# Moving the output tail into the last pipeline steps, and reordering the tensor engine's expert, projection and feature-transpose work

A Trainium2 kernel in raw Bass, reviewed for correctness before it was run.

## The reference

~~~python
import numpy as np
import jax
import jax.numpy as jnp
def _softmax(x, axis=-1):
    return jax.nn.softmax(x, axis=axis)
def _gelu(x):
    return jax.nn.gelu(x, approximate=True)
def _silu(x):
    return jax.nn.silu(x)
def _sigmoid(x):
    return jax.nn.sigmoid(x)
def _layernorm(x, axis=-1, eps=1e-05):
    m = jnp.mean(x, axis=axis, keepdims=True)
    v = jnp.var(x, axis=axis, keepdims=True)
    return (x - m) / jnp.sqrt(v + eps)
def _scatter_add(tgt, idx, src, axis=0):
    return tgt.at[idx].add(src)
def _segment_sum(src, seg, n):
    return jax.ops.segment_sum(src, seg, n)
kernel_name = 'mk_prb_d1_jaxref_r8_dde385'
def setup_inputs(seed: int=0):
    np.random.seed(seed)
    _w = jnp.asarray
    def _L0_attn_setup():
        import jax, jax.numpy as jnp
        import numpy as np
        N, L, D, A, F, B = (4, 512, 128, 128, 512, 8)
        EPS_LN = 1e-06
        EPS_Z = 1e-06
        def _layernorm(x, scale, bias):
            m = jnp.mean(x, axis=-1, keepdims=True)
            v = jnp.mean(jnp.square(x - m), axis=-1, keepdims=True)
            return (x - m) * jax.lax.rsqrt(v + EPS_LN) * scale + bias
        def _block(x, p):
            Wq, bq, Wk, bk, Wv, bv, Wo, bo, ln1_s, ln1_b, Wf1, bf1, Wf2, bf2, ln2_s, ln2_b = p
            residual = x
            q = jnp.einsum('nld,da->nla', x, Wq) + bq
            k = jnp.einsum('nld,da->nla', x, Wk) + bk
            v = jnp.einsum('nld,da->nla', x, Wv) + bv
            Q = jax.nn.elu(q) + 1.0
            K = jax.nn.elu(k) + 1.0
            KV = jnp.einsum('nsh,nsh->nh', K, v)
            Ksum = jnp.sum(K, axis=1)
            Z = 1.0 / (Q * Ksum[:, None, :] + EPS_Z)
            V = Q * KV[:, None, :] * Z
            attn = jax.nn.gelu(jnp.einsum('nla,ad->nld', V, Wo) + bo)
            x = _layernorm(attn + residual, ln1_s, ln1_b)
            residual = x
            h = jax.nn.gelu(jnp.einsum('nld,df->nlf', x, Wf1) + bf1)
            ff = jax.nn.gelu(jnp.einsum('nlf,fd->nld', h, Wf2) + bf2)
            x = _layernorm(ff + residual, ln2_s, ln2_b)
            return (x, None)
        key = jax.random.key(seed)
        ks = jax.random.split(key, 10)
        s = 0.02
        x = jax.random.normal(ks[0], (N, L, D), dtype=jnp.float32)
        Wq = jax.random.normal(ks[1], (B, D, A), dtype=jnp.float32) * s
        Wk = jax.random.normal(ks[2], (B, D, A), dtype=jnp.float32) * s
        Wv = jax.random.normal(ks[3], (B, D, A), dtype=jnp.float32) * s
        Wo = jax.random.normal(ks[4], (B, A, D), dtype=jnp.float32) * s
        Wf1 = jax.random.normal(ks[5], (B, D, F), dtype=jnp.float32) * s
        Wf2 = jax.random.normal(ks[6], (B, F, D), dtype=jnp.float32) * s
        return {'x': x, 'Wq': Wq, 'bq': jnp.zeros((B, A), jnp.float32), 'Wk': Wk, 'bk': jnp.zeros((B, A), jnp.float32), 'Wv': Wv, 'bv': jnp.zeros((B, A), jnp.float32), 'Wo': Wo, 'bo': jnp.zeros((B, D), jnp.float32), 'ln1_s': jnp.ones((B, D), jnp.float32), 'ln1_b': jnp.zeros((B, D), jnp.float32), 'Wf1': Wf1, 'bf1': jnp.zeros((B, F), jnp.float32), 'Wf2': Wf2, 'bf2': jnp.zeros((B, D), jnp.float32), 'ln2_s': jnp.ones((B, D), jnp.float32), 'ln2_b': jnp.zeros((B, D), jnp.float32)}
    _L0_attn_in = _L0_attn_setup()
    def _L0_ffn_setup():
        import jax, jax.numpy as jnp
        import numpy as np
        B, S, D, E, F = (2, 256, 128, 8, 512)
        key = jax.random.key(seed)
        ks = jax.random.split(key, 4)
        return {'hidden_states': jax.random.normal(ks[0], (B, S, D), dtype=jnp.float32), 'Wr': jax.random.normal(ks[1], (D, E), dtype=jnp.float32) * (1.0 / np.sqrt(D)), 'W1': jax.random.normal(ks[2], (E, D, F), dtype=jnp.float32) * (1.0 / np.sqrt(D)), 'b1': jnp.zeros((E, F), dtype=jnp.float32), 'W2': jax.random.normal(ks[3], (E, F, D), dtype=jnp.float32) * (1.0 / np.sqrt(F)), 'b2': jnp.zeros((E, D), dtype=jnp.float32)}
    _L0_ffn_in = _L0_ffn_setup()
    _d = {'L0_attn_x': _L0_attn_in['x'], 'L0_attn_Wq': _L0_attn_in['Wq'], 'L0_attn_bq': _L0_attn_in['bq'], 'L0_attn_Wk': _L0_attn_in['Wk'], 'L0_attn_bk': _L0_attn_in['bk'], 'L0_attn_Wv': _L0_attn_in['Wv'], 'L0_attn_bv': _L0_attn_in['bv'], 'L0_attn_Wo': _L0_attn_in['Wo'], 'L0_attn_bo': _L0_attn_in['bo'], 'L0_attn_ln1_s': _L0_attn_in['ln1_s'], 'L0_attn_ln1_b': _L0_attn_in['ln1_b'], 'L0_attn_Wf1': _L0_attn_in['Wf1'], 'L0_attn_bf1': _L0_attn_in['bf1'], 'L0_attn_Wf2': _L0_attn_in['Wf2'], 'L0_attn_bf2': _L0_attn_in['bf2'], 'L0_attn_ln2_s': _L0_attn_in['ln2_s'], 'L0_attn_ln2_b': _L0_attn_in['ln2_b'], 'L0_ffn_Wr': _L0_ffn_in['Wr'], 'L0_ffn_W1': _L0_ffn_in['W1'], 'L0_ffn_b1': _L0_ffn_in['b1'], 'L0_ffn_W2': _L0_ffn_in['W2'], 'L0_ffn_b2': _L0_ffn_in['b2']}
    _x0 = _d['L0_attn_x']
    _d['L0_attn_x'] = jax.random.normal(jax.random.fold_in(jax.random.key(seed), 1), (2, 2048, 128), dtype=_x0.dtype)
    del _x0
    return _d
def reference(L0_attn_x, L0_attn_Wq, L0_attn_bq, L0_attn_Wk, L0_attn_bk, L0_attn_Wv, L0_attn_bv, L0_attn_Wo, L0_attn_bo, L0_attn_ln1_s, L0_attn_ln1_b, L0_attn_Wf1, L0_attn_bf1, L0_attn_Wf2, L0_attn_bf2, L0_attn_ln2_s, L0_attn_ln2_b, L0_ffn_Wr, L0_ffn_W1, L0_ffn_b1, L0_ffn_W2, L0_ffn_b2):
    def _L0_attn_ref(x, Wq, bq, Wk, bk, Wv, bv, Wo, bo, ln1_s, ln1_b, Wf1, bf1, Wf2, bf2, ln2_s, ln2_b):
        import jax, jax.numpy as jnp
        import numpy as np
        N, L, D, A, F, B = (4, 512, 128, 128, 512, 8)
        EPS_LN = 1e-06
        EPS_Z = 1e-06
        def _layernorm(x, scale, bias):
            m = jnp.mean(x, axis=-1, keepdims=True)
            v = jnp.mean(jnp.square(x - m), axis=-1, keepdims=True)
            return (x - m) * jax.lax.rsqrt(v + EPS_LN) * scale + bias
        def _block(x, p):
            Wq, bq, Wk, bk, Wv, bv, Wo, bo, ln1_s, ln1_b, Wf1, bf1, Wf2, bf2, ln2_s, ln2_b = p
            residual = x
            q = jnp.einsum('nld,da->nla', x, Wq) + bq
            k = jnp.einsum('nld,da->nla', x, Wk) + bk
            v = jnp.einsum('nld,da->nla', x, Wv) + bv
            Q = jax.nn.elu(q) + 1.0
            K = jax.nn.elu(k) + 1.0
            KV = jnp.einsum('nsh,nsh->nh', K, v)
            Ksum = jnp.sum(K, axis=1)
            Z = 1.0 / (Q * Ksum[:, None, :] + EPS_Z)
            V = Q * KV[:, None, :] * Z
            attn = jax.nn.gelu(jnp.einsum('nla,ad->nld', V, Wo) + bo)
            x = _layernorm(attn + residual, ln1_s, ln1_b)
            residual = x
            h = jax.nn.gelu(jnp.einsum('nld,df->nlf', x, Wf1) + bf1)
            ff = jax.nn.gelu(jnp.einsum('nlf,fd->nld', h, Wf2) + bf2)
            x = _layernorm(ff + residual, ln2_s, ln2_b)
            return (x, None)
        params = (Wq, bq, Wk, bk, Wv, bv, Wo, bo, ln1_s, ln1_b, Wf1, bf1, Wf2, bf2, ln2_s, ln2_b)
        out, _ = jax.lax.scan(_block, x, params)
        return out
    def _L0_ffn_ref(hidden_states, Wr, W1, b1, W2, b2):
        import jax, jax.numpy as jnp
        import numpy as np
        B, S, D, E, F = (2, 256, 128, 8, 512)
        b, s, d = hidden_states.shape
        e = Wr.shape[1]
        x = hidden_states.reshape(b * s, d)
        router_logits = x @ Wr
        router_probs = jax.nn.softmax(router_logits, axis=-1)
        expert_idx = jnp.argmax(router_probs, axis=-1)
        p_max = jnp.max(router_probs, axis=-1, keepdims=True)
        def expert_mlp(w1, bb1, w2, bb2):
            h = jax.nn.gelu(x @ w1 + bb1, approximate=False)
            return h @ w2 + bb2
        outs = jax.vmap(expert_mlp)(W1, b1, W2, b2)
        onehot = jax.nn.one_hot(expert_idx, e, dtype=x.dtype)
        next_states = jnp.einsum('te,etd->td', onehot, outs)
        out = p_max * next_states
        return out.reshape(b, s, d)
    x = L0_attn_x
    xn = _layernorm(x, axis=-1)
    x = x + _L0_attn_ref(xn, L0_attn_Wq, L0_attn_bq, L0_attn_Wk, L0_attn_bk, L0_attn_Wv, L0_attn_bv, L0_attn_Wo, L0_attn_bo, L0_attn_ln1_s, L0_attn_ln1_b, L0_attn_Wf1, L0_attn_bf1, L0_attn_Wf2, L0_attn_bf2, L0_attn_ln2_s, L0_attn_ln2_b) + _L0_ffn_ref(xn, L0_ffn_Wr, L0_ffn_W1, L0_ffn_b1, L0_ffn_W2, L0_ffn_b2)
    return x
_drawn_inputs = setup_inputs
def setup_inputs(seed=0):
    import zlib
    import numpy as np
    out = dict(_drawn_inputs(seed))
    spreads = {'L0_attn_bq': (0.0, 2.0),
     'L0_attn_bk': (0.0, 2.0),
     'L0_attn_bv': (0.0, 0.472),
     'L0_attn_bo': (0.0, 0.1),
     'L0_attn_ln1_s': (1.0, 0.2),
     'L0_attn_ln1_b': (0.0, 0.1),
     'L0_attn_bf1': (0.0, 0.505),
     'L0_attn_bf2': (0.0, 0.1),
     'L0_attn_ln2_s': (1.0, 0.2),
     'L0_attn_ln2_b': (0.0, 0.1),
     'L0_ffn_b1': (0.0, 0.593),
     'L0_ffn_b2': (0.0, 0.407)}
    factors = {'L0_attn_Wq': 64.0, 'L0_attn_Wk': 8.0, 'L0_attn_Wv': 4.425, 'L0_attn_Wo': 3.111}
    for name, (base, spread) in spreads.items():
        noise = np.random.default_rng([zlib.crc32(name.encode()), seed]).standard_normal(out[name].shape)
        drawn = base * np.exp(spread * noise) if base else spread * noise
        out[name] = jnp.asarray(drawn.astype(out[name].dtype))
    for name, factor in factors.items():
        out[name] = (out[name] * factor).astype(out[name].dtype)
    return out
~~~

## The kernel before

This version passed the check below.

Parts that the change does not touch are left out, as marked.

~~~python
import concourse.bass as bass
from concourse import mybir
from contextlib import ExitStack
L, D, F, E = 8, 128, 512, 8
T, P = 4096, 128
SEQ_TILES = 4
TS = 512
TILES = T // TS
STEPS = L * TILES
TT = T // P
MT = TT + E - 1
MTP = MT + 1
FC = F // P
EPS_LN, EPS_IN, EPS_Z = 1e-6, 1e-5, 1e-6
CQ, CK, CV, CF1 = 0, D, 2 * D, 3 * D
SCOLS = 3 * D + F
CO, CF2, CP = 0, D, D + F
BQ, BK, BV, BO, S1C, B1C, BF2, S2C, B2C, BF1 = range(10)
WCOLS = CP + 9 + FC
PAIRS = MTP // 2
MCOLS = 2 * F + FC
def build(nc, x, spack, wpack, wr, mpack, b2, out):
    f32, f32r, bf16, i32, u32 = mybir.dt.float32, mybir.dt.float32r, mybir.dt.bfloat16, mybir.dt.int32, mybir.dt.uint32
    ALU, ACT, AX = mybir.AluOpType, mybir.ActivationFunctionType, mybir.AxisListType
    ctx = ExitStack()
    with ctx:
        def sb(name, shape, dt=f32):
            return ctx.enter_context(nc.sbuf_tensor(name, shape, dt))
        def sem(name):
            return ctx.enter_context(nc.semaphore(name))
        xs = nc.dram_tensor("moe_in", (MTP * P, D), f32, kind="Internal").ap()
        ys = nc.dram_tensor("moe_out", (MTP * P, D), f32, kind="Internal").ap()
# ... lines 33 to 104 left out
        B = [ctx.enter_context(nc.psum_tensor(f"bank{i}", [P, TS], f32)) for i in range(8)]
# ... lines 106 to 124 left out
        LOOP = range(2, 50)
        PSTEPS = (2, 4, 6, 8, 12, 14)
        PTURN = len(PSTEPS)
# ... lines 128 to 137 left out
        def ok(i):
            return 0 <= i < STEPS
        def pair(j):
            if j < LOOP.start:
                return None
# ... lines 143 to 153 left out
        def lay(i):
            return i // TILES % 2
        def vec(i, c):
            return w[:, lay(i), CP + c:CP + c + 1]
        def seq(i):
            return i // SEQ_TILES % 2
        def nseq(i, n):
            return n(0.25) + i // SEQ_TILES + 1
        def wait_input(eng, a, n):
            if a >= TILES:
                eng.wait_ge(xo_d[1], n(1) + a - TILES + 1)
            else:
                eng.wait_ge(xT_d, a + 1)
            if a >= 1:
                eng.wait_ge(qkv_mm, n(3) + 3 * a)
        @block.sync
        def _(eng):
            for c in range(4):
                eng.dma_start(x0[:, 8 * c:8 * c + 8, :],
                              x[c * 1024:(c + 1) * 1024, :].rearrange("(a p) d -> p a d", p=P)).then_inc(in_x[c], 16)
            eng.dma_start(wrs[:, :], wr).then_inc(in_r, 16)
            eng.dma_start(wst[:, :], spack[0, :, :]).then_inc(in_s, 16)
            for m in range(2):
                eng.dma_start(w[:, m, :], wpack[m, :, :]).then_inc(in_w[m], 16)
            eng.wait_ge(consts, 1)
            xz = xs.rearrange("(p a) d -> p (a d)", p=P)
            for c in range(MTP * D // TS):
                eng.dma_start(xz[:, c * TS:(c + 1) * TS], zero).then_inc(zeroed, 16)
            def split_weights(m):
                eng.wait_ge(wl_d, m)
                eng.dma_start(wst[:, :], spack[bass.ds(m, 1), :, :].rearrange("l p c -> p (l c)")).then_inc(in_s, 16)
            def load_experts(row):
                for i in range(2):
                    ex = eng.value_load(exi[0:1, bass.ds(row + i, 1)], min_val=0, max_val=E - 1)
                    eng.dma_start(wm[:, i, :], mpack[bass.ds(ex, 1), :, :].rearrange("e p c -> p (e c)")).then_inc(m_w[i], 16)
                    eng.dma_start(b2r[0:1, i, :], b2[bass.ds(ex, 1), :]).then_inc(m_w[i], 16)
                    eng.dma_start(mx[:, i, :], xs[bass.ds((row + i) * P, P), :]).then_inc(m_w[i], 16)
            def step(j, n):
                if j == 1:
# ... lines 193 to 198 left out
                if (j + 7) % TILES == 0 and (j + 7) // TILES < L:
                    m = (j + 7) // TILES
                    if m >= 2:
                        eng.wait_ge(xo_d[1], n(1) + j - 1)
                        eng.dma_start(w[:, m % 2, :], wpack[bass.ds(n(0.125) + m, 1), :, :].rearrange("l p c -> p (l c)")).then_inc(in_w[m % 2], 16)
                p = pair(j)
                if p is not None:
                    eng.wait_ge(m_f2, n(PTURN / 16) + p + 1)
                    if p + 1 < PAIRS:
                        load_experts(n(PTURN / 16) * 2 + 2 * (p + 1))
                    eng.wait_ge(m_y, n(PTURN / 16) + p + 1)
                    eng.dma_start(ys[bass.ds((n(PTURN / 16) + p) * (2 * P), 2 * P), :].rearrange("(i p) d -> p i d", i=2), my[:, :, :]).then_inc(m_st, 16)
            steps(eng, step, first=-7)
            ov = out.rearrange("(g a p) d -> g p a d", p=P, a=4)
            for g in range(TILES):
                eng.wait_ge(fin_r2, 4 * (g + 1))
                eng.dma_start(ov[g], res[:, g % 4, :, :]).then_inc(fin_st[g % 4], 16)
            for g in range(4):
                eng.wait_ge(fin_st[g], 16 * TILES // 4)
        @block.gpsimd
        def _(eng):
            eng.memset(nil[:, :], 0.0).then_inc(consts, 1)
            eng.memset(ident[:, :], 0.0).then_inc(consts, 1)
            eng.memset(mhalf[:, :], -0.5).then_inc(consts, 1)
            eng.memset(epst[:, :], EPS_LN).then_inc(consts, 1)
            eng.memset(one[:, :], 1.0).then_inc(consts, 1)
            eng.memset(onesb[:, :], 1.0).then_inc(consts, 1)
            eng.memset(onest[:, :], 1.0).then_inc(consts, 1)
            eng.memset(ones_r[:, :], 1.0).then_inc(consts, 1)
            eng.iota(w8[:, :], [[-1, E]], base=E, channel_multiplier=0, allow_small_or_imprecise_dtypes=True).then_inc(consts, 1)
            eng.iota(tix[:, :], [[1, MTP]], base=0, channel_multiplier=0, allow_small_or_imprecise_dtypes=True).then_inc(consts, 1)
            eng.wait_ge(consts, 10)
            eng.affine_select(out=ident[:, :], in_=ident[:, :], compare_op=ALU.not_equal, fill=1.0,
# ... lines 232 to 234 left out
            def split_weights(a, n):
                eng.wait_ge(in_s, n(2) + 2 * a + 16)
                eng.tensor_tensor(out=wh[:, lay(a), :], in0=wst[:, :], in1=nil[:, :], op=ALU.add).then_inc(wh_d, 1)
                eng.wait_ge(wh_d, n(0.125) + a // TILES + 1)
                eng.tensor_tensor(out=wl[:, lay(a), :], in0=wst[:, :], in1=wh[:, lay(a), :].bitcast(f32), op=ALU.subtract).then_inc(wl_d, 1)
            eng.wait_ge(ag0_d, 1)
            eng.tensor_scalar(rs0[:, 0, :], ag0[:, :, 1], EPS_IN, 1.0, ALU.add, ALU.mult).then_inc(ve0_d, 1)
            eng.wait_ge(ve0_d, 1)
            eng.tensor_tensor(out=rs0[:, 1, :], in0=rs0[:, 0, :], in1=mhalf[:, :], op=ALU.pow).then_inc(rs0_d, 1)
            split_weights(0, lambda k: 0)
            SCATTER = {-4: (4, 5), -3: (6,), -2: (7,), -1: (0, 1), 0: (2,), 1: (3,)}
            def scatter(first):
                for t in range(first, first + 4):
                    eng.indirect_dma_start(xs, bass.IndirectOffsetOnAxis(ap=slot[:, t:t + 1], axis=0),
                                           xn[:, t, :], None).then_inc(scattered[t // (TT // 2)], 16)
            def norm_root(g, i, n):
                eng.wait_ge(ag_d[i], n(1) + g + 1)
                eng.tensor_tensor(out=ve[:, i, :], in0=ag[:, i, :, 1], in1=epst[:, :], op=ALU.add).then_inc(ve_d[i], 1)
                eng.wait_ge(ve_d[i], n(1) + g + 1)
                eng.tensor_tensor(out=rstd[:, i, :], in0=ve[:, i, :], in1=mhalf[:, 0:4], op=ALU.pow).then_inc(rs_d[i], 1)
            def step(j, n):
                a = j + 6
                if ok(j - 2):
                    norm_root(j - 2, 1, n)
                if ok(j):
                    norm_root(j, 0, n)
                if ok(a):
                    eng.wait_ge(xh_d, n(1) + a + 1)
                    eng.tensor_tensor(out=xl[:, :], in0=xT[:, tile_of(a)], in1=xh[:, :].bitcast(f32), op=ALU.subtract).then_inc(xl_d, 1)
                if ok(j):
                    eng.wait_ge(x1h_d, n(1) + j + 1)
                    eng.tensor_tensor(out=x1l[:, :], in0=x1[:, j % 2, :], in1=x1h[:, :].bitcast(f32), op=ALU.subtract).then_inc(x1l_d, 1)
                if ok(a + 1) and (a + 1) % TILES == 0:
                    split_weights(a + 1, n)
                if j == -4:
                    eng.wait_ge(slots_d, 1)
                    eng.wait_ge(zeroed, 16 * (MTP * D // TS))
                if -4 <= j < 2:
                    for q in SCATTER[j]:
                        scatter(q * 4)
                if 57 <= j < 61:
                    if j == 57:
                        eng.wait_ge(m_st, 16 * PAIRS)
                    eng.wait_ge(KV_d, j + 4)
                    for t in (*range(4 * (j - 57), 4 * (j - 56)), *range(4 * (j - 53), 4 * (j - 52))):
                        eng.indirect_dma_start(xg[:, t, :], None, ys,
                                               bass.IndirectOffsetOnAxis(ap=slot[:, t:t + 1], axis=0)).then_inc(gathered, 16)
            steps(eng, step)
        @block.scalar
        def _(eng):
            for g in range(TILES):
                eng.wait_ge(xn_T, 4 * (g + 1))
                eng.activation(xT[:, g * TS:(g + 1) * TS], B[g % 2][:, :], ACT.Copy).then_inc(xT_d, 1)
            def probabilities():
                eng.wait_ge(rdiff, 1)
                eng.activation(re[:, :, :].rearrange("p t e -> p (t e)"), rd[:, :, :].rearrange("p t e -> p (t e)"), ACT.Exp).then_inc(rexp, 1)
            def expert_gelus(p, n):
                nc.scalar.preload_act_table_set("gelu_and_others")
                for i in range(2):
                    eng.wait_ge(m_f1, n(PTURN / 16) * 2 + 2 * p + i + 1)
                    for f in range(FC):
                        last = eng.activation(mh[:, i, f, :], HB[i][:, f * P:(f + 1) * P], ACT.Gelu,
                                              bias=wm[:, i, 2 * F + f:2 * F + f + 1])
                    last.then_inc(m_h, 1)
                nc.scalar.preload_act_table_set("gelu_apprx_tanh_and_others")
            def step(j, n):
# ... lines 301 to 306 left out
                if ok(v):
                    if v >= 4:
                        eng.wait_ge(KV_d, n(1) + v - 3)
                    eng.wait_ge(qkv_mm, n(3) + 3 * v + 3)
                    eng.wait_ge(qkv_ev, n(3) + 3 * v + 2)
                    eng.activation(vz[:, v % 4, :], QKV[(3 * v + 2) % 2][:, :], ACT.Identity, bias=vec(v, BV)).then_inc(qkv_ev, 1)
                if j == 1:
                    eng.wait_ge(scattered[1], 16 * TT // 2)
# ... lines 315 to 318 left out
                if ok(j - 2) and j % 2 == 0:
                    eng.wait_ge(feat_d[1], n(1) + j - 1)
                    eng.activation(xT[:, tile_of(j - 2)], OB[:, :], ACT.Identity, scale=vec(j - 2, S2C), bias=vec(j - 2, B2C)).then_inc(xo_d[1], 1)
                if ok(j + 6) and j % 2 == 0:
                    wait_input(eng, j + 6, n)
                    eng.activation(xh[:, :], xT[:, tile_of(j + 6)], ACT.Copy).then_inc(xh_d, 1)
                if j % 2:
                    window(j, n)
# ... lines 327 to 331 left out
                if ok(j) and not by_vector(j):
                    eng.wait_ge(feat_d[0], n(1) + j + 1)
                    eng.activation(x1[:, j % 2, :], OB[:, :], ACT.Identity, scale=vec(j, S1C), bias=vec(j, B1C)).then_inc(xo_d[0], 1)
                    eng.wait_ge(xo_d[0], n(1) + j + 1)
                    eng.activation(x1h[:, :], x1[:, j % 2, :], ACT.Copy).then_inc(x1h_d, 1)
                a = j + 6
                if ok(a) and not by_vector(j):
                    if a >= 4:
                        eng.wait_ge(KV_d, n(1) + a - 3)
                        eng.wait_ge(Q_d, n(1) + a - 3)
                    for c, (dst, b) in enumerate(((kz[:, a % 4, :], BK), (qz[:, a % TILES, :], BQ))):
                        eng.wait_ge(qkv_mm, n(3) + 3 * a + c + 1)
                        eng.activation(dst, QKV[(3 * a + c) % 2][:, :], ACT.Identity, bias=vec(a, b)).then_inc(qkv_ev, 1)
            def window(j, n):
                ap = [a for a in (j + 4, j + 5) if ok(a)]
# ... lines 347 to 349 left out
                if ap:
                    eng.wait_ge(min_d, n(2) + 2 * ap[-1] + 2)
                for a in ap:
                    eng.activation(mk[:, a % 4, :], mk[:, a % 4, :], ACT.Exp).then_inc(exp_k, 1)
# ... lines 354 to 369 left out
        def _(eng):
            for t in range(TT):
                eng.wait_ge(in_x[t // 8], 16)
                eng.bn_stats(st0[:, t, :], x0[:, t, :]).then_inc(st0_d, 1)
            for t in range(TT):
                eng.wait_ge(st0_d, TT)
# ... lines 376 to 397 left out
            def place():
# ... lines 399 to 415 left out
                link(eng.tensor_reduce(slf[:, :], cum[:, :, :], AX.X, ALU.add))
                eng.tensor_copy(slot[:, :], slf[:, :]).then_inc(slots_d, 1)
                link(eng.tensor_scalar(exf[:, :], tix[:, :], 0.0, -1.0, ALU.mult, ALU.add))
                for e in range(E):
# ... lines 420 to 422 left out
            def probability():
                eng.wait_ge(rexp, 1)
                link(eng.tensor_reduce(psm[:, :], re[:, :, :], AX.X, ALU.add))
                link(eng.reciprocal(pmax[:, :], psm[:, :]))
            def add(g, i, n):
                if i == 0:
                    eng.wait_ge(o_gelu, n(1) + g + 1)
                    eng.tensor_tensor(out=ybuf[:, 0, :], in0=OB[:, :], in1=xT[:, tile_of(g)], op=ALU.add).then_inc(y_d[0], 1)
                else:
                    eng.wait_ge(f2_gelu, n(1) + g + 1)
                    eng.tensor_tensor(out=ybuf[:, 1, :], in0=O2[:, :], in1=x1[:, g % 2, :], op=ALU.add).then_inc(y_d[1], 1)
            def statistics(g, i, n):
                eng.wait_ge(tok_d[i], n(1) + g + 1)
                for c in range(4):
                    last = eng.bn_stats(st[:, i, c, :], TOK[i][:, c * P:(c + 1) * P])
                last.then_inc(bn_d[i], 1)
            def moments(g, i, n):
                eng.wait_ge(in_x[0], 16)
                eng.wait_ge(bn_d[i], n(1) + g + 1)
                for c in range(4):
                    last = eng.bn_aggr(ag[:, i, c, :], st[:, i, c, :])
                last.then_inc(ag_d[i], 1)
            def scale(g, i, n):
                eng.wait_ge(rs_d[i], n(1) + g + 1)
                for c in range(4):
                    last = eng.tensor_scalar(nbuf[:, i, c * P:(c + 1) * P], TOK[i][:, c * P:(c + 1) * P], ag[:, i, c, 0:1],
                                             rstd[:, i, c:c + 1], ALU.subtract, ALU.mult)
                last.then_inc(nrm_d[i], 1)
            def negatives(a, n):
                eng.wait_ge(qkv_ev, n(3) + 3 * a + 1)
                eng.tensor_scalar(mk[:, a % 4, :], kz[:, a % 4, :], 0.0, None, ALU.min).then_inc(min_d, 1)
                eng.wait_ge(qkv_ev, n(3) + 3 * a + 2)
                eng.tensor_scalar(mq[:, a % 4, :], qz[:, a % TILES, :], 0.0, None, ALU.min).then_inc(min_d, 1)
            def sum_k(a, n):
                eng.wait_ge(exp_k, n(1) + a + 1)
                eng.scalar_tensor_tensor(out=mk[:, a % 4, :], in0=kz[:, a % 4, :], scalar=1.0, in1=mk[:, a % 4, :],
                                         op0=ALU.add, op1=ALU.max, accum_out=kp[:, a % TILES:a % TILES + 1]).then_inc(K_d, 1)
            def sum_kv(a, n):
                eng.wait_ge(K_d, n(1) + a + 1)
                eng.wait_ge(qkv_ev, n(3) + 3 * a + 3)
                eng.scalar_tensor_tensor(out=vz[:, a % 4, :], in0=vz[:, a % 4, :], scalar=1.0, in1=mk[:, a % 4, :],
                                         op0=ALU.mult, op1=ALU.mult, accum_out=kvp[:, a % TILES:a % TILES + 1]).then_inc(KV_d, 1)
            def queries(a, n):
                eng.wait_ge(exp_q, n(1) + a + 1)
                eng.tensor_scalar(mq[:, a % 4, :], mq[:, a % 4, :], -1.0, 1.0, ALU.add, ALU.add).then_inc(eq_d, 1)
                eng.wait_ge(eq_d, n(1) + a + 1)
                eng.scalar_tensor_tensor(out=qz[:, a % TILES, :], in0=qz[:, a % TILES, :], scalar=1.0, in1=mq[:, a % 4, :],
                                         op0=ALU.add, op1=ALU.max).then_inc(Q_d, 1)
            def nth(a, k, n):
                return n(1.25) + 5 * (a // SEQ_TILES) + k
            def whole_sum_k(a, n):
                s, first = seq(a), a % TILES - 3
                eng.wait_ge(K_d, n(1) + a + 1)
                eng.tensor_reduce(ks[:, s, 0:1], kp[:, first:first + 4], AX.X, ALU.add).then_inc(cchain, 1)
                eng.wait_ge(cchain, nth(a, 1, n))
                eng.tensor_scalar(ks[:, s, 2:3], ks[:, s, 0:1], 1.0 / EPS_Z, None, ALU.mult).then_inc(coef_d, 1)
            def alpha(a, n):
                s, first = seq(a), a % TILES - 3
                eng.tensor_scalar(ks[:, s, 3:4], ks[:, s, 0:1], 1e-30, None, ALU.max).then_inc(cchain, 1)
                eng.wait_ge(cchain, nth(a, 2, n))
                eng.reciprocal(ks[:, s, 4:5], ks[:, s, 3:4]).then_inc(cchain, 1)
                eng.wait_ge(KV_d, n(1) + a + 1)
                eng.tensor_reduce(ks[:, s, 1:2], kvp[:, first:first + 4], AX.X, ALU.add).then_inc(cchain, 1)
                eng.wait_ge(cchain, nth(a, 4, n))
                eng.tensor_tensor(out=ks[:, s, 5:6], in0=ks[:, s, 1:2], in1=ks[:, s, 4:5], op=ALU.mult).then_inc(cchain, 1)
                eng.wait_ge(cchain, nth(a, 5, n))
                eng.tensor_scalar(nwo[:, s, :], w[:, lay(a), CO:CO + D], ks[:, s, 5:6], -1.0, ALU.mult, ALU.mult).then_inc(nwo_d, 1)
            def step(j, n):
                a, p, g, b = j + 6, pair(j), j + 1, j + 4
                if ok(j) and j % SEQ_TILES == 0:
                    eng.wait_ge(bo_mm, nseq(j, n))
                    eng.tensor_scalar(bo2[:, seq(j):seq(j) + 1], TOK[0][:, 0:1], vec(j, BO), None, ALU.add).then_inc(bo_d, 1)
                if ok(j):
                    add(j, 0, n)
                if ok(j - 2):
                    statistics(j - 2, 1, n)
                if ok(j - 2):
                    moments(j - 2, 1, n)
                if ok(j):
                    statistics(j, 0, n)
                    moments(j, 0, n)
                if pair(j - 1) is not None:
                    d = pair(j - 1)
                    eng.wait_ge(m_f2, n(PTURN / 16) + d + 1)
                    if d >= 1:
                        eng.wait_ge(m_st, n(6) + 16 * d)
                    eng.tensor_copy(my[:, :, :], QKV[a % 2][:, 0:2 * D].rearrange("p (i d) -> p i d", i=2)).then_inc(m_y, 1)
                if ok(j - 2):
                    scale(j - 2, 1, n)
                if p is not None:
                    eng.wait_ge(m_T, n(PTURN / 16) + p + 1)
                    eng.tensor_copy(mxT[:, :, :], QKV[a % 2][:, 0:2 * P].rearrange("p (i t) -> p i t", i=2)).then_inc(m_xT, 1)
                if ok(b) and b % SEQ_TILES == 3:
                    sum_k(b, n)
                    whole_sum_k(b, n)
                if j % 2:
                    if ok(j - 2):
                        eng.wait_ge(feat_d[1], n(1) + j - 1)
                        eng.tensor_scalar(xT[:, tile_of(j - 2)], OB[:, :], vec(j - 2, S2C), vec(j - 2, B2C), ALU.mult, ALU.add).then_inc(xo_d[1], 1)
                    if ok(a):
                        wait_input(eng, a, n)
                        eng.tensor_copy(xh[:, :], xT[:, tile_of(a)]).then_inc(xh_d, 1)
                if ok(j):
                    scale(j, 0, n)
# ... lines 527 to 538 left out
                if ok(j) and by_vector(j):
                    eng.wait_ge(feat_d[0], n(1) + j + 1)
                    eng.tensor_scalar(x1[:, j % 2, :], OB[:, :], vec(j, S1C), vec(j, B1C), ALU.mult, ALU.add).then_inc(xo_d[0], 1)
                    eng.wait_ge(xo_d[0], n(1) + j + 1)
                    eng.tensor_copy(x1h[:, :], x1[:, j % 2, :]).then_inc(x1h_d, 1)
                if ok(a) and by_vector(j):
                    if a >= 4:
                        eng.wait_ge(KV_d, n(1) + a - 3)
                    eng.wait_ge(qkv_ev, n(3) + 3 * a)
                    eng.wait_ge(qkv_mm, n(3) + 3 * a + 1)
                    eng.tensor_scalar(kz[:, a % 4, :], bank(a, 0), vec(a, BK), None, ALU.add).then_inc(qkv_ev, 1)
                if ok(b) and b % SEQ_TILES == 3:
                    alpha(b, n)
                if ok(a) and by_vector(j):
                    eng.wait_ge(qkv_mm, n(3) + 3 * a + 2)
                    eng.tensor_scalar(qz[:, a % TILES, :], bank(a, 1), vec(a, BQ), None, ALU.add).then_inc(qkv_ev, 1)
                if ok(b) and j % 2 and b % SEQ_TILES != 3:
                    sum_kv(b, n)
                if ok(a - 1) and j % 2 == 0 and p is None:
                    negatives(a - 1, n)
                if j == -6:
                    choose()
                if j == -5:
                    place()
                if j == -3:
                    probability()
                if ok(j - 1):
                    add(j - 1, 1, n)
                if ok(a - 1) and j % 2 == 0 and p is not None:
                    negatives(a - 1, n)
                if ok(a) and j % 2 == 0:
                    negatives(a, n)
            steps(eng, step)
            for g in range(TILES):
                eng.wait_ge(fin_T, 4 * (g + 1))
                if g >= 4:
                    eng.wait_ge(fin_st[g % 4], 16)
                eng.tensor_tensor(out=res[:, g % 4, :, :], in0=B[g % 2][:, :].rearrange("p (a d) -> p a d", a=4),
                                  in1=x0[:, 4 * g:4 * g + 4, :], op=ALU.add).then_inc(fin_r1, 1)
                eng.wait_ge(fin_r1, g + 1)
                if g == 0:
                    eng.wait_ge(gathered, 16 * TT)
                for c in range(4):
                    t = 4 * g + c
                    eng.scalar_tensor_tensor(out=res[:, g % 4, c, :], in0=xg[:, t, :], scalar=pmax[:, t:t + 1],
                                             in1=res[:, g % 4, c, :], op0=ALU.mult, op1=ALU.add).then_inc(fin_r2, 1)
        @block.tensor
        def _(eng):
            eng.wait_ge(consts, 12)
            for g in range(TILES):
                eng.wait_ge(xn_d, 4 * (g + 1))
                if g >= 2:
                    eng.wait_ge(xT_d, g - 1)
                for c in range(4):
                    eng.transpose(B[g % 2][:, c * P:(c + 1) * P], xn[:, 4 * g + c, :], ident[:, :]).then_inc(xn_T, 1)
            def logits():
                eng.wait_ge(in_r, 16)
                for t in range(TT):
                    eng.wait_ge(xT_d, t // 4 + 1)
                    last = eng.matmul(B[2][:, t * E:(t + 1) * E], xT[:, t * P:(t + 1) * P], wrs[:, :], start=True, stop=True)
                last.then_inc(logits_d, 1)
            def counts():
                eng.wait_ge(onehot_d, 1)
                ohv = ohb[:, :, :].rearrange("p t e -> p (t e)")
                eng.matmul(B[3][:, 0:TT * E], onesb[:, :], ohv, start=True, stop=True)
                eng.matmul(B[4][:, 0:TT * E], tri[:, :], ohv, start=True, stop=True).then_inc(counts_d, 1)
            def W(i, c, width=D):
                return w[:, lay(i), c:c + width]
            def to_tokens(g, i, n):
# ... lines 608 to 610 left out
                for c in range(4):
                    last = eng.transpose(TOK[i][:, c * P:(c + 1) * P], ybuf[:, i, c * P:(c + 1) * P], ident[:, :])
                last.then_inc(tok_d[i], 1)
            def to_features(g, i, n):
                eng.wait_ge(nrm_d[i], n(1) + g + 1)
                if i == 0 and g >= 2:
                    eng.wait_ge(xo_d[1], n(1) + g - 1)
                if i == 1 and g + 2 >= STEPS:
                    eng.wait_ge(xo_d[0], STEPS)
                    eng.wait_ge(xo_d[1], g)
                for c in range(4):
                    last = eng.transpose(OB[:, c * P:(c + 1) * P], nbuf[:, i, c * P:(c + 1) * P], ident[:, :])
                last.then_inc(feat_d[i], 1)
            def of_upper(out, i, c, high):
                eng.matmul(out, wh[:, lay(i), c:c + P], high, start=True, stop=False)
                eng.matmul(out, wl[:, lay(i), c:c + P], high, start=False, stop=False)
            def of_lower(out, i, c, low):
                return eng.matmul(out, wh[:, lay(i), c:c + P], low, start=False, stop=True)
            def expert_rows(p, a, n):
                for i in range(2):
                    eng.wait_ge(m_w[i], n(18) + 48 * p + 48)
                eng.wait_ge(qkv_ev, n(3) + 3 * a - 1)
                for i in range(2):
                    last = eng.transpose(QKV[a % 2][:, i * P:(i + 1) * P], mx[:, i, :], ident[:, :])
                last.then_inc(m_T, 1)
            def expert_up(p, n):
                eng.wait_ge(m_xT, n(PTURN / 16) + p + 1)
                for i in range(2):
                    for f in range(FC):
                        last = eng.matmul(HB[i][:, f * P:(f + 1) * P], wm[:, i, f * P:(f + 1) * P], mxT[:, i, :],
                                          start=True, stop=True)
                    last.then_inc(m_f1, 1)
            def expert_down(p, a, n):
                eng.wait_ge(qkv_ev, n(3) + 3 * a + 2)
                for i in range(2):
                    eng.wait_ge(m_h, n(PTURN / 16) * 2 + 2 * p + i + 1)
                    for f in range(FC):
                        eng.matmul(QKV[(a + 1) % 2][:, i * D:(i + 1) * D], mh[:, i, f, :], wm[:, i, F + f * D:F + (f + 1) * D],
                                   start=(f == 0), stop=False)
                    last = eng.matmul(QKV[(a + 1) % 2][:, i * D:(i + 1) * D], ones_r[:, :], b2r[:, i, :], start=False, stop=True)
                last.then_inc(m_f2, 1)
            def project(a, n):
                if a % TILES == 0:
                    eng.wait_ge(in_w[lay(a)], n(1) + a // (2 * TILES) * 16 + 16)
                    eng.wait_ge(wl_d, n(0.125) + a // TILES + 1)
                eng.wait_ge(xh_d, n(1) + a + 1)
                for c in range(2):
                    if 3 * a + c >= 2:
                        eng.wait_ge(qkv_ev, n(3) + 3 * a + c - 1)
                    of_upper(bank(a, c), a, (CK, CQ)[c], xh[:, :])
                eng.wait_ge(xl_d, n(1) + a + 1)
                for c in range(2):
                    of_lower(bank(a, c), a, (CK, CQ)[c], xl[:, :]).then_inc(qkv_mm, 1)
            def project_v(a, n):
                eng.wait_ge(qkv_ev, n(3) + 3 * a + 1)
                of_upper(bank(a, 2), a, CV, xh[:, :])
                of_lower(bank(a, 2), a, CV, xl[:, :]).then_inc(qkv_mm, 1)
            def hidden(g, f, n):
                for c in (f, f + 1):
                    if 4 * g + c >= 2:
                        eng.wait_ge(h_gelu, n(4) + 4 * g + c - 1)
                    of_upper(HB[c % 2][:, :], g, CF1 + c * P, x1h[:, :])
                if f == 0:
                    eng.wait_ge(x1l_d, n(1) + g + 1)
                for c in (f, f + 1):
                    of_lower(HB[c % 2][:, :], g, CF1 + c * P, x1l[:, :]).then_inc(h_mm, 1)
            def step(j, n):
                a, p, g = j + 6, pair(j), j - 1
                def attend():
                    eng.wait_ge(s_d, n(1) + j + 1)
                    if j % SEQ_TILES == 0:
                        eng.wait_ge(nwo_d, nseq(j, n))
                    if j >= 1:
                        eng.wait_ge(xo_d[0], n(1) + j)
                    eng.matmul(OB[:, :], nwo[:, seq(j), :], sz[:, j % 4, :], start=True, stop=True).then_inc(o_mm, 1)
                if ok(j) and j % SEQ_TILES != 0:
                    attend()
                if ok(a - 1):
                    project_v(a - 1, n)
                if ok(g):
                    eng.wait_ge(x1h_d, n(1) + g + 1)
                    if pair(j - 1) is not None:
                        eng.wait_ge(m_h, n(PTURN / 16) * 2 + 2 * pair(j - 1) + 2)
                    hidden(g, 0, n)
                if ok(j) and j % SEQ_TILES == 0:
                    eng.wait_ge(nwo_d, nseq(j, n))
                    if j >= 1:
                        eng.wait_ge(nrm_d[0], n(1) + j)
                    eng.matmul(TOK[0][:, 0:1], W(j, CO), ks[:, seq(j), 5:6], start=True, stop=True).then_inc(bo_mm, 1)
                    attend()
                if ok(j - 2):
                    to_tokens(j - 2, 1, n)
                if ok(j):
                    to_tokens(j, 0, n)
                if ok(g):
                    hidden(g, 2, n)
                if pair(j - 1) is not None:
                    expert_down(pair(j - 1), a - 1, n)
                if p is not None:
                    expert_rows(p, a, n)
                if ok(g) and g >= 1:
                    eng.wait_ge(y_d[1], n(1) + g)
                for f in range(FC):
                    if f == 2:
                        if ok(j - 2):
                            to_features(j - 2, 1, n)
                        if p is not None:
                            if ok(g):
                                eng.wait_ge(h_gelu, n(4) + 4 * g + FC)
                            expert_up(p, n)
                    if ok(g):
                        eng.wait_ge(h_gelu, n(4) + 4 * g + f + 1)
                        last = eng.matmul(O2[:, :], W(g, CF2 + f * D), hb[:, f, :], start=(f == 0), stop=(f == FC - 1))
                        if f == FC - 1:
                            last.then_inc(f2_mm, 1)
                if ok(j):
                    to_features(j, 0, n)
                if ok(a):
                    if pair(j - 1) is not None:
                        eng.wait_ge(m_y, n(PTURN / 16) + pair(j - 1) + 1)
                    project(a, n)
                if j == -6:
                    logits()
                if j == -5:
                    counts()
            steps(eng, step)
            for g in range(TILES):
                eng.wait_ge(xo_d[1], STEPS - TILES + g + 1)
                if g >= 2:
                    eng.wait_ge(fin_r1, g - 1)
                for c in range(4):
                    eng.transpose(B[g % 2][:, c * P:(c + 1) * P], xT[:, g * TS + c * P:g * TS + (c + 1) * P], ident[:, :]).then_inc(fin_T, 1)
def kernel(**inputs):
    import numpy as np
    import concourse.bacc as bacc
    from concourse import mybir as mb
    from concourse.bass_utils import run_bass_kernel_spmd as run
    a = {k: np.asarray(v) for k, v in inputs.items()}
    at = {k[8:]: v for k, v in a.items() if k.startswith("L0_attn_")}
    ff = {k[7:]: v for k, v in a.items() if k.startswith("L0_ffn_")}
    vecs = [at[n][:, :, None] for n in ("bq", "bk", "bv", "bo", "ln1_s", "ln1_b", "bf2", "ln2_s", "ln2_b")]
    wf2 = at["Wf2"].reshape(L, FC, P, D).transpose(0, 2, 1, 3).reshape(L, P, FC * D)
    bf1 = at["bf1"].reshape(L, FC, P).transpose(0, 2, 1)
    spack = np.ascontiguousarray(np.concatenate([at["Wq"], at["Wk"], at["Wv"], at["Wf1"]], axis=2))
    wpack = np.ascontiguousarray(np.concatenate([at["Wo"], wf2, *vecs, bf1], axis=2))
    w2 = ff["W2"].reshape(E, FC, P, D).transpose(0, 2, 1, 3).reshape(E, P, FC * D)
    mpack = np.ascontiguousarray(np.concatenate([ff["W1"], w2, ff["b1"].reshape(E, FC, P).transpose(0, 2, 1)], axis=2))
# ... lines 758 to 760 left out
    args = [nc.dram_tensor(n, v.shape, mb.dt.from_np(v.dtype), kind="ExternalInput").ap() for n, v in arrays.items()]
    o = nc.dram_tensor("out", (T, D), mb.dt.float32, kind="ExternalOutput").ap()
# ... lines 763 to 766 left out
~~~

## The change

The change hides the kernel's tail under its last pipeline steps. The final transposes and residual adds for groups 0 to 6 now run at steps 61 to 65 in the QKV banks, which are idle by then, and only group 7 is left after the loop. The expert gathers are issued earlier in each gpsimd step. On the tensor engine, the second expert matmul is split into two halves, and on odd steps `to_features(j, 0)` goes between the upper and lower parts of the K/Q projection, so that the engine has work while it waits for `xl`.

~~~diff
--- before.py
+++ after.py
@@ -165,8 +165,10 @@
             else:
                 eng.wait_ge(xT_d, a + 1)
             if a >= 1:
                 eng.wait_ge(qkv_mm, n(3) + 3 * a)
+        def finished(j):
+            return {61: (0, 1), 62: (2,), 63: (3, 4), 64: (5,), 65: (6,)}.get(j, ())
         @block.sync
         def _(eng):
             for c in range(4):
                 eng.dma_start(x0[:, 8 * c:8 * c + 8, :],
@@ -251,35 +253,40 @@
                 eng.wait_ge(ag_d[i], n(1) + g + 1)
                 eng.tensor_tensor(out=ve[:, i, :], in0=ag[:, i, :, 1], in1=epst[:, :], op=ALU.add).then_inc(ve_d[i], 1)
                 eng.wait_ge(ve_d[i], n(1) + g + 1)
                 eng.tensor_tensor(out=rstd[:, i, :], in0=ve[:, i, :], in1=mhalf[:, 0:4], op=ALU.pow).then_inc(rs_d[i], 1)
+            def gather(j, part):
+                if not 57 <= j < 61:
+                    return
+                if part[0] == 0:
+                    eng.wait_ge(m_st, 16 * PAIRS)
+                    eng.wait_ge(KV_d, j + 4)
+                groups = (*range(4 * (j - 57), 4 * (j - 56)), *range(4 * (j - 53), 4 * (j - 52)))
+                for t in (groups[i] for i in part):
+                    eng.indirect_dma_start(xg[:, t, :], None, ys,
+                                           bass.IndirectOffsetOnAxis(ap=slot[:, t:t + 1], axis=0)).then_inc(gathered, 16)
             def step(j, n):
                 a = j + 6
                 if ok(j - 2):
                     norm_root(j - 2, 1, n)
                 if ok(j):
                     norm_root(j, 0, n)
+                gather(j, range(6))
                 if ok(a):
                     eng.wait_ge(xh_d, n(1) + a + 1)
                     eng.tensor_tensor(out=xl[:, :], in0=xT[:, tile_of(a)], in1=xh[:, :].bitcast(f32), op=ALU.subtract).then_inc(xl_d, 1)
                 if ok(j):
                     eng.wait_ge(x1h_d, n(1) + j + 1)
                     eng.tensor_tensor(out=x1l[:, :], in0=x1[:, j % 2, :], in1=x1h[:, :].bitcast(f32), op=ALU.subtract).then_inc(x1l_d, 1)
+                gather(j, range(6, 8))
                 if ok(a + 1) and (a + 1) % TILES == 0:
                     split_weights(a + 1, n)
                 if j == -4:
                     eng.wait_ge(slots_d, 1)
                     eng.wait_ge(zeroed, 16 * (MTP * D // TS))
                 if -4 <= j < 2:
                     for q in SCATTER[j]:
                         scatter(q * 4)
-                if 57 <= j < 61:
-                    if j == 57:
-                        eng.wait_ge(m_st, 16 * PAIRS)
-                    eng.wait_ge(KV_d, j + 4)
-                    for t in (*range(4 * (j - 57), 4 * (j - 56)), *range(4 * (j - 53), 4 * (j - 52))):
-                        eng.indirect_dma_start(xg[:, t, :], None, ys,
-                                               bass.IndirectOffsetOnAxis(ap=slot[:, t:t + 1], axis=0)).then_inc(gathered, 16)
             steps(eng, step)
         @block.scalar
         def _(eng):
             for g in range(TILES):
@@ -486,8 +493,21 @@
                 eng.wait_ge(cchain, nth(a, 4, n))
                 eng.tensor_tensor(out=ks[:, s, 5:6], in0=ks[:, s, 1:2], in1=ks[:, s, 4:5], op=ALU.mult).then_inc(cchain, 1)
                 eng.wait_ge(cchain, nth(a, 5, n))
                 eng.tensor_scalar(nwo[:, s, :], w[:, lay(a), CO:CO + D], ks[:, s, 5:6], -1.0, ALU.mult, ALU.mult).then_inc(nwo_d, 1)
+            def finish(g):
+                if g == 0:
+                    eng.wait_ge(gathered, 16 * TT)
+                eng.wait_ge(fin_T, 4 * (g + 1))
+                if g >= 4:
+                    eng.wait_ge(fin_st[g % 4], 16)
+                eng.tensor_tensor(out=res[:, g % 4, :, :], in0=QKV[g % 2][:, :].rearrange("p (a d) -> p a d", a=4),
+                                  in1=x0[:, 4 * g:4 * g + 4, :], op=ALU.add).then_inc(fin_r1, 1)
+                eng.wait_ge(fin_r1, g + 1)
+                for c in range(4):
+                    t = 4 * g + c
+                    eng.scalar_tensor_tensor(out=res[:, g % 4, c, :], in0=xg[:, t, :], scalar=pmax[:, t:t + 1],
+                                             in1=res[:, g % 4, c, :], op0=ALU.mult, op1=ALU.add).then_inc(fin_r2, 1)
             def step(j, n):
                 a, p, g, b = j + 6, pair(j), j + 1, j + 4
                 if ok(j) and j % SEQ_TILES == 0:
                     eng.wait_ge(bo_mm, nseq(j, n))
@@ -567,22 +587,12 @@
                 if ok(a - 1) and j % 2 == 0 and p is not None:
                     negatives(a - 1, n)
                 if ok(a) and j % 2 == 0:
                     negatives(a, n)
+                for i in finished(j):
+                    finish(i)
             steps(eng, step)
-            for g in range(TILES):
-                eng.wait_ge(fin_T, 4 * (g + 1))
-                if g >= 4:
-                    eng.wait_ge(fin_st[g % 4], 16)
-                eng.tensor_tensor(out=res[:, g % 4, :, :], in0=B[g % 2][:, :].rearrange("p (a d) -> p a d", a=4),
-                                  in1=x0[:, 4 * g:4 * g + 4, :], op=ALU.add).then_inc(fin_r1, 1)
-                eng.wait_ge(fin_r1, g + 1)
-                if g == 0:
-                    eng.wait_ge(gathered, 16 * TT)
-                for c in range(4):
-                    t = 4 * g + c
-                    eng.scalar_tensor_tensor(out=res[:, g % 4, c, :], in0=xg[:, t, :], scalar=pmax[:, t:t + 1],
-                                             in1=res[:, g % 4, c, :], op0=ALU.mult, op1=ALU.add).then_inc(fin_r2, 1)
+            finish(TILES - 1)
         @block.tensor
         def _(eng):
             eng.wait_ge(consts, 12)
             for g in range(TILES):
@@ -639,17 +649,17 @@
                     for f in range(FC):
                         last = eng.matmul(HB[i][:, f * P:(f + 1) * P], wm[:, i, f * P:(f + 1) * P], mxT[:, i, :],
                                           start=True, stop=True)
                     last.then_inc(m_f1, 1)
-            def expert_down(p, a, n):
-                eng.wait_ge(qkv_ev, n(3) + 3 * a + 2)
-                for i in range(2):
-                    eng.wait_ge(m_h, n(PTURN / 16) * 2 + 2 * p + i + 1)
-                    for f in range(FC):
-                        eng.matmul(QKV[(a + 1) % 2][:, i * D:(i + 1) * D], mh[:, i, f, :], wm[:, i, F + f * D:F + (f + 1) * D],
-                                   start=(f == 0), stop=False)
-                    last = eng.matmul(QKV[(a + 1) % 2][:, i * D:(i + 1) * D], ones_r[:, :], b2r[:, i, :], start=False, stop=True)
-                last.then_inc(m_f2, 1)
+            def expert_down(p, a, i, n):
+                if i == 0:
+                    eng.wait_ge(qkv_ev, n(3) + 3 * a + 2)
+                for f in range(FC):
+                    eng.matmul(QKV[(a + 1) % 2][:, i * D:(i + 1) * D], mh[:, i, f, :], wm[:, i, F + f * D:F + (f + 1) * D],
+                               start=(f == 0), stop=False)
+                last = eng.matmul(QKV[(a + 1) % 2][:, i * D:(i + 1) * D], ones_r[:, :], b2r[:, i, :], start=False, stop=True)
+                if i == 1:
+                    last.then_inc(m_f2, 1)
             def project(a, n):
                 if a % TILES == 0:
                     eng.wait_ge(in_w[lay(a)], n(1) + a // (2 * TILES) * 16 + 16)
                     eng.wait_ge(wl_d, n(0.125) + a // TILES + 1)
@@ -657,8 +667,9 @@
                 for c in range(2):
                     if 3 * a + c >= 2:
                         eng.wait_ge(qkv_ev, n(3) + 3 * a + c - 1)
                     of_upper(bank(a, c), a, (CK, CQ)[c], xh[:, :])
+            def project_lower(a, n):
                 eng.wait_ge(xl_d, n(1) + a + 1)
                 for c in range(2):
                     of_lower(bank(a, c), a, (CK, CQ)[c], xl[:, :]).then_inc(qkv_mm, 1)
             def project_v(a, n):
@@ -673,8 +684,16 @@
                 if f == 0:
                     eng.wait_ge(x1l_d, n(1) + g + 1)
                 for c in (f, f + 1):
                     of_lower(HB[c % 2][:, :], g, CF1 + c * P, x1l[:, :]).then_inc(h_mm, 1)
+            def last_transposes(g):
+                eng.wait_ge(xo_d[1], STEPS - TILES + g + 1)
+                if g < 2:
+                    eng.wait_ge(qkv_ev, 3 * STEPS)
+                else:
+                    eng.wait_ge(fin_r1, g - 1)
+                for c in range(4):
+                    eng.transpose(QKV[g % 2][:, c * P:(c + 1) * P], xT[:, g * TS + c * P:g * TS + (c + 1) * P], ident[:, :]).then_inc(fin_T, 1)
             def step(j, n):
                 a, p, g = j + 6, pair(j), j - 1
                 def attend():
                     eng.wait_ge(s_d, n(1) + j + 1)
@@ -699,14 +718,16 @@
                     eng.matmul(TOK[0][:, 0:1], W(j, CO), ks[:, seq(j), 5:6], start=True, stop=True).then_inc(bo_mm, 1)
                     attend()
                 if ok(j - 2):
                     to_tokens(j - 2, 1, n)
+                if pair(j - 1) is not None:
+                    expert_down(pair(j - 1), a - 1, 0, n)
                 if ok(j):
                     to_tokens(j, 0, n)
                 if ok(g):
                     hidden(g, 2, n)
                 if pair(j - 1) is not None:
-                    expert_down(pair(j - 1), a - 1, n)
+                    expert_down(pair(j - 1), a - 1, 1, n)
                 if p is not None:
                     expert_rows(p, a, n)
                 if ok(g) and g >= 1:
                     eng.wait_ge(y_d[1], n(1) + g)
@@ -722,25 +743,26 @@
                         eng.wait_ge(h_gelu, n(4) + 4 * g + f + 1)
                         last = eng.matmul(O2[:, :], W(g, CF2 + f * D), hb[:, f, :], start=(f == 0), stop=(f == FC - 1))
                         if f == FC - 1:
                             last.then_inc(f2_mm, 1)
-                if ok(j):
+                if ok(j) and not j % 2:
                     to_features(j, 0, n)
                 if ok(a):
                     if pair(j - 1) is not None:
                         eng.wait_ge(m_y, n(PTURN / 16) + pair(j - 1) + 1)
                     project(a, n)
+                if ok(j) and j % 2:
+                    to_features(j, 0, n)
+                if ok(a):
+                    project_lower(a, n)
                 if j == -6:
                     logits()
                 if j == -5:
                     counts()
+                for i in finished(j):
+                    last_transposes(i)
             steps(eng, step)
-            for g in range(TILES):
-                eng.wait_ge(xo_d[1], STEPS - TILES + g + 1)
-                if g >= 2:
-                    eng.wait_ge(fin_r1, g - 1)
-                for c in range(4):
-                    eng.transpose(B[g % 2][:, c * P:(c + 1) * P], xT[:, g * TS + c * P:g * TS + (c + 1) * P], ident[:, :]).then_inc(fin_T, 1)
+            last_transposes(TILES - 1)
 def kernel(**inputs):
     import numpy as np
     import concourse.bacc as bacc
     from concourse import mybir as mb
~~~

## The check

The check is the build for the chip, then a run in the instruction-level simulator with its race detector on. The run must end, and the outputs must be finite and agree with the reference within bounds. The ways it can end:

A. it passes
B. a data race: two accesses to the same memory (SBUF, PSUM or DRAM) that nothing orders, a PSUM bank conflict among them
C. a semaphore race: a wait that different increments can meet, or an increment or clear that is not ordered with a wait and can change what the wait sees
D. deadlock or hang: instructions wait on each other for ever, whether the build finds the cycle, the simulator stops, or the run times out
E. NaN or inf turns up in an output or on the way
F. wrong values: finite, but they differ from the reference by more than the check allows
G. a read of memory that was never written or still holds another tile's data, or an access out of bounds
H. the build refuses the kernel: no space, an operand or instruction that the hardware rules do not allow, or a check of the builder such as low-precision accumulation
I. the chip stops the program with an error

## The review, before the run

**QKV banks reused for the final transposes.** `project(63)` runs at step 57 and `project_v(63)` at step 58. The last expert pair is 19; it starts at step 52 and its down matmul runs at step 53.
- `last_transposes(0)` and `(1)` wait `qkv_ev, 3 * STEPS` = 192. That is the total of all evacuations, so no reader of either bank remains.
- The expert copies out of these banks are covered by the `m_xT` and `m_y` waits earlier in the tensor program.
- From g = 2, `fin_r1, g - 1` means the add of group g-2 has read the same bank. Vector reads one bank while the tensor engine fills the other.

**Data for the final transposes.** Group g needs `xo_d[1]` >= 57+g. Tile 56+g is evacuated in step 58+g. The schedule {61: 0,1; 62: 2; 63: 3,4; 64: 5; 65: 6} asks for steps 58/59, 60, 61/62, 63 and 64, each earlier than the asking step. Group 7 follows step 65. Step 65 must exist, because `ok(j - 2)` needs it for tile 63.

**Deadlock in the tail.** Vector's `finish` at the end of step j waits for `fin_T` from the end of the tensor engine's step j. That step needs only vector work placed before `finish`.
- `last_transposes(2)` at step 62 needs `fin_r1` >= 1, from step 61.
- `(4)` at step 63 needs 3, from step 62. `(5)` needs 4 and `(6)` needs 5, both from step 63. Group 7 needs 6, from step 64.
- `finish(4)` needs `fin_st[0]`. Sync has no visible late work in its steps and can store group 0 once `fin_r2` reaches 4.

**Gathers.** `m_st` and `KV_d, j + 4` are still waited before the first six, and the last two follow on the same engine. `KV_d` >= j+4 means `sum_kv(j+3)`, which belongs to vector's step j-1. `norm_root(j, 0)` precedes the gather, so vector can reach `scale(j, 0)` without `xl` or `x1l`. No cycle appears. All 32 increments of 16 are required before `finish(0)` continues, so every read of `xg` is covered.

**expert_down without its `m_h` wait.** The same step already waits `m_h` >= 2*pair+2 before `hidden(g, 0, n)`, which covers both halves.
- Half 0 still waits `qkv_ev` >= 3a+2, so the Q evacuation of that bank is done.
- `project_v` and its scalar reader use the other bank.
- `m_f2` is raised only after half 1, so neither the `my` copy nor the next expert load can start early.
- Half 1's `start` clears the bank's written bits but not its data (the Trainium skill, "PSUM — Partial Sum Buffer"). Half 0 is complete by then, so its result survives.

**Odd-step order.** Upper `project` waits for `xh_d`, which vector produces before `scale(j, 0)`. It also waits for V of a-1, which scalar evacuates after the early `project_v`. Neither needs `to_features(j, 0)`. The transposes go to `OB`, a separate bank, so the open K and Q accumulations are untouched. `project_lower` still waits `xl_d` and raises `qkv_mm` twice. The `xh` rewrite still waits `qkv_mm` >= 3a.

**Semaphores.** `fin_T`, `fin_r1` and `fin_r2` each have one producing engine, and their totals are unchanged. Group 4's store into `fin_st[0]` cannot begin before `finish(4)` has passed its wait.

**Shapes and numerics.** The `[P, 4, 128]` views match. The order of sums within each accumulation is unchanged.

**Least trusted place.** `res` is now written from step 61, while hidden activations and attention are still live until steps 63 and 64. Its allocation is in the omitted lines. If it shared bytes with `hb` or `sz`, the old post-loop position protected it and the new one would not. Nothing visible shows such sharing. The `KV_d` waits point to `xg` sharing with the K/V buffers, and those waits are kept.

A 0.78, B 0.09, C 0.02, D 0.05, E 0.01, F 0.02, G 0.01, H 0.01, I 0.01

Forecast: A

## The result

The version passed the check.

## Which parts matter

Each of these was run through the same check:

- the change without its part at lines 490 to 584 (from `def step(j, n):`) of the kernel before: deadlocked ("DeadlockException: Deadlock detected! / simulate(): machine quiescent with 39 timeline(s) still parked — deadlock: /   core 0 I-1354: parked on SemWait { wait: SyncWait { sync_type: semaphore, id: 172, ant_name: Some("ag_d2"), wait_mode: sem_ge_imm, wait_value: Some(62), wait_reg: None }, receive_overhead_ns: 35 }")

## Why

**Vector and tensor parts of the tail.** In tensor code order, step 62 ends with `last_transposes(2)`, which holds `eng.wait_ge(fin_r1, g - 1)` with g = 2, so it needs `fin_r1` >= 1. Everything of step 63, `attend()` included, stands after it. In vector code order the new version runs `finish(0)` and `finish(1)` at the end of step 61, before anything of step 63. `finish(0)` waits for the gathers that gpsimd issues in steps 57 to 60 and for four transposes that the tensor engine issues at the end of its own step 61; neither stands behind `last_transposes(2)`, so the increment arrives.

The run with the vector part left out shows what this is worth. There the vector engine raises `fin_r1` only after its whole loop.
- Its step 63 begins with `add(63, 0)`, which waits `o_gelu` >= 64.
- That gelu needs `o_mm` from `attend()` in tensor step 63, behind the blocked `last_transposes(2)`.
- So tensor waits for vector's code after the loop, while vector waits for tensor's next step.

The printed wait fits. In step 63 gpsimd runs `norm_root(61, 1)` and waits for 62 on `ag_d[1]`, and vector's `moments(61, 1)` stands after the blocked `add(63, 0)`. Reading `ag_d2` as `ag_d[1]` is an inference: the same value on `ag_d[0]` belongs to step 61, which nothing blocks.

**Schedule.** Group g waits `xo_d[1], STEPS - TILES + g + 1` = 57+g. Tile 56+g is evacuated in step 58+g, and `finished` asks no earlier than step 59+g. Asking at 57+g would make the tensor engine wait for an evacuation whose transposes stand in its own next step, a deadlock by the code (not run).

**QKV banks.** Groups 0 and 1 wait `qkv_ev, 3 * STEPS` = 192, the last projection evacuation. Later groups wait for the add of group g-2, which read the same bank. Whether other waits would cover the first two without the 192 is not run.

**Result slots.** `finish(4)` waits `fin_st[0]`. Sync's store of group 0 stands after sync's own steps and waits for `fin_r2` >= 4 from step 61; neither visibly depends on `finish(4)`.

**Gathers.** The first six of each step moved ahead of `xl` and `x1l`, with `KV_d, j + 4` kept; the last two still follow `x1l`. V of tile j+3 is projected in tensor step j-2, while `xl` of tile j+6 (in these steps, step 57 alone) serves step j and `x1l` of tile j serves step j+1. Some of vector's `sum_kv` calls are among the lines left out, so that the early wait closes no cycle rests also on the pass. `finish(0)` still waits `gathered, 16 * TT`.

**Split expert matmul.** The `m_h` wait dropped from `expert_down` is covered by `eng.wait_ge(m_h, n(PTURN / 16) * 2 + 2 * pair(j - 1) + 2)` before `hidden(g, 0, n)` in the same step. Half 1's `start` clears written bits over the bank, not data, as the Trainium skill's page "PSUM — Partial Sum Buffer" states. Half 0 is complete by then, and no other group is open in that bank. `m_f2` rises only after half 1; raising it after half 0 would release the `my` copy early (not run).

**Odd-step order.** Upper `project` needs `xh_d`, which vector raises on odd steps before `scale(j, 0)`. Gpsimd runs `norm_root(j, 0)` before `xl`. The transposes between the two projection halves write `OB`, not the open K and Q banks.

**Not settled.** Only one part was left out in a run. The aliasing of `res` and `xg`, the `steps` helper and the scalar gelu lines are among the lines left out; that they hold rests on the pass.

## On a chip

The pass was in the simulator with its race detector, and no chip run is shown. By the Trainium skill's page "PSUM — Partial Sum Buffer", two engines on one bank and quadrant at once raise an error on the chip; here the semaphore waits in the code keep the vector adds and the transposes on different QKV banks. Whether the tail becomes shorter is shown by nothing here.

## The review in hindsight

The forecast was right. The deciding step was the count in "Deadlock in the tail": "`last_transposes(2)` at step 62 needs `fin_r1` >= 1, from step 61." The left-out run deadlocks when that increment moves back behind the vector loop, so the dependence named there is real.

One step was thin. "That step needs only vector work placed before `finish`" was stated for the whole tensor step without listing its waits. It holds, but listing them, as with `attend()` and `o_gelu` for step 63, would have shown why the tensor part cannot go in without the vector part.

The doubt about where `res` lies was fair, since its allocation is among the lines left out, and the pass closes it only for this layout.

## What to carry to other kernels

When work moves from after a loop into its last trips, write down for each moved wait the trip in which its increment is issued on the other engine. Check that the other engine's program before that increment needs nothing, directly or through a third engine, that stands after the wait on the waiting engine. Move both sides of a bank handshake together: the run with only the vector side left behind deadlocked. When a wait is dropped, find what already covers it, as here the earlier wait on the same engine and in the same trip that already reaches the same count.
